# A change to a kernel

A Trainium2 kernel in raw Bass. Each change is traced through the code before it is run; then its result is given, and at the end why.

## The inputs

From the reference program:

~~~python
kernel_name = 'mk_seq_postln_d2_jaxref_r8_7c21d0'
~~~

The reference program's inputs, by name, type and shape:

~~~text
L0_attn_x: float32 [4, 1024, 128]
L0_attn_Wq: float32 [128, 128]
L0_attn_Wk: float32 [128, 128]
L0_attn_Wv: float32 [128, 128]
L0_attn_Wo: float32 [128, 128]
L0_ffn_router_W: float32 [128, 8]
L0_ffn_router_b: float32 [8]
L0_ffn_ln_g: float32 [8, 128]
L0_ffn_ln_b: float32 [8, 128]
L0_ffn_W1: float32 [8, 128, 512]
L0_ffn_b1: float32 [8, 512]
L0_ffn_W2: float32 [8, 512, 128]
L0_ffn_b2: float32 [8, 128]
L1_attn_Wq: float32 [128, 128]
L1_attn_Wk: float32 [128, 128]
L1_attn_Wv: float32 [128, 128]
L1_attn_Wbeta: float32 [128, 16]
L1_attn_b_beta: float32 [16]
L1_attn_Wo: float32 [128, 128]
L1_attn_b_o: float32 [128]
L1_attn_ln_g: float32 [128]
L1_attn_ln_b: float32 [128]
L1_ffn_norm1_w: float32 [128]
L1_ffn_norm2_w: float32 [128]
L1_ffn_wq: float32 [128, 128]
L1_ffn_wk: float32 [128, 128]
L1_ffn_wv: float32 [128, 128]
L1_ffn_wo: float32 [128, 128]
L1_ffn_router_w: float32 [128, 8]
L1_ffn_sh_gate: float32 [128, 256]
L1_ffn_sh_up: float32 [128, 256]
L1_ffn_sh_down: float32 [256, 128]
L1_ffn_e_gate: float32 [8, 128, 256]
L1_ffn_e_up: float32 [8, 128, 256]
L1_ffn_e_down: float32 [8, 256, 128]
~~~

## The kernel

This version passes the check below. Parts that the changes do not touch are left out, as marked.

~~~python
from contextlib import ExitStack
import concourse.bass as bass
from concourse import mybir
F32 = mybir.dt.float32
BF16 = mybir.dt.bfloat16
ALU = mybir.AluOpType
ACT = mybir.ActivationFunctionType
AX = mybir.AxisListType
P = 128
B, T = 4, 1024
NT = T // P
H, HD = 16, 8
G = 4
UPB = H // G
NU = B * UPB
HALF = 512
CH = B * T // HALF
CT = HALF // P
E = 8
# ... lines 20 to 23 left out
SCALE = float(HD) ** -0.5
# ... lines 25 to 37 left out
class Chain:
    def __init__(self, engine, semaphore, base=0):
        self.engine, self.semaphore, self.base, self.k = engine, semaphore, base, 0
# ... lines 41 to 43 left out
    def settle(self):
        self.engine.wait_ge(self.semaphore, self.base + self.k)
# ... lines 46 to 80 left out
def make_rstd(pool, chain, rstd, src, tmp, minus_half, scale, eps, stats_ready, rstd_ready, occasion, passed):
    pool.wait_ge(stats_ready, occasion + 1)
    apart(pool, passed)
    chain.do(pool.tensor_scalar(tmp, src, scale, eps, ALU.mult, ALU.add))
    pool.tensor_tensor(rstd, tmp, minus_half, ALU.pow).then_inc(rstd_ready, 1)
def setup(nc, A, M):
    with ExitStack() as ctx:
        sem = lambda name: new_semaphore(nc, M, "su_" + name)
        sb = lambda name, shape, dt=F32: ctx.enter_context(nc.sbuf_tensor("su_" + name, shape, dt))
# ... lines 90 to 92 left out
        wo_sp = sb("wo_sp", [P, UPB, G, 32])
# ... lines 94 to 117 left out
        def _(sp):
# ... lines 119 to 126 left out
            wo = A["L1_ffn_wo"].rearrange("(g j d) n -> j d g n", j=G, d=HD)
            for j in range(G):
                sp.dma_start(M["wop1"][32 * j:32 * j + HD, :, :], wo[j]).then_inc(placed, 16)
            sp.wait_ge(placed, 16 * (G + 3))
        @block.gpsimd
        def _(pool):
# ... lines 133 to 141 left out
            for t in (M["identF"], M["identB"]):
                ch.mark(pool.affine_select(out=t[:], in_=t[:], compare_op=ALU.not_equal, fill=1.0, base=0,
                                           pattern=[[-1, P]], channel_multiplier=1))
            bf = M["before"][:]
            ch.mark(pool.affine_select(out=bf, in_=bf, compare_op=ALU.is_ge, fill=1.0, base=0,
                                       pattern=[[-1, E], [1, E]], channel_multiplier=0))
            g3 = group[:].rearrange("p (h d) -> p h d", d=HD)
            ch.do(pool.affine_select(out=g3, in_=g3, compare_op=ALU.is_ge, fill=0.0, base=0,
                                     pattern=[[-HD, H], [0, HD]], channel_multiplier=1))
            ch.do(pool.affine_select(out=g3, in_=g3, compare_op=ALU.is_ge, fill=0.0, base=HD - 1,
                                     pattern=[[HD, H], [0, HD]], channel_multiplier=-1))
            low = lambda ap: pool.affine_select(out=ap, in_=ap, compare_op=ALU.is_ge, fill=MASKED, base=0,
                                                pattern=[[1, P]], channel_multiplier=-1)
            high = lambda ap: pool.affine_select(out=ap, in_=ap, compare_op=ALU.is_ge, fill=MASKED, base=0,
# ... lines 156 to 166 left out
        def _(dve):
            dve.wait_ge(weights_in, 16 * NLOAD)
            dve.wait_ge(consts, 3)
            dve.tensor_copy(wo_sp[:, :, :, 0:HD],
                            wo_nat[:].rearrange("p (g j d) -> p g j d", g=UPB, j=G)).then_inc(spread, 1)
# ... lines 172 to 182 left out
        def _(pe):
# ... lines 184 to 195 left out
            pe.wait_ge(placed, 16 * (G + 3))
# ... lines 197 to 200 left out
def read_x(nc, A, M):
    with ExitStack() as ctx:
        sem = lambda name: new_semaphore(nc, M, "rx_" + name)
# ... lines 204 to 209 left out
        def _(sp):
            sp.dma_start(xb[:], x[0]).then_inc(x_in, 16)
            with sp.Fori(1, B) as b:
# ... lines 213 to 217 left out
        def _(dve):
            with dve.Fori(0, B) as b:
# ... lines 220 to 222 left out
        def _(pe):
            with pe.Fori(0, B) as b:
# ... lines 225 to 230 left out
        def _(act):
            act.sem_inc(freed, 1)
            with act.Fori(0, B) as b:
                act.wait_ge(flipped, b + 1)
                act.activation(M["XT"][:, b, :], pt[:].rearrange("p t c -> p (t c)"), ACT.Copy).then_inc(freed, 1)
def project_qkv(nc, M, name, src, w):
    with ExitStack() as ctx:
        sem = lambda n: new_semaphore(nc, M, f"{name}_{n}")
        sb = lambda n, shape, dt=F32: ctx.enter_context(nc.sbuf_tensor(f"{name}_{n}", shape, dt))
# ... lines 240 to 245 left out
        v9 = sb("v9", [P, UPB, NT, G, HD + 1])
# ... lines 247 to 256 left out
        def _(pe):
            with pe.Fori(0, B) as b:
# ... lines 259 to 276 left out
        def _(act):
            act.sem_inc(v_kept, 1)
            with act.Fori(0, B) as b:
                for n in range(2):
                    act.wait_ge(projected, 2 * b + n + 1)
                    act.wait_ge(parts_out, 32 * UPB * b + 1)
                    act.activation(parts[n][:, 0, :], prod[n][:], ACT.Copy).then_inc(first, 1)
                act.wait_ge(v_ready, b + 1)
                act.wait_ge(v_flipped, b + 1)
                act.activation(vT[:], pv[:], ACT.Copy).then_inc(v_kept, 1)
                for n in range(2):
                    act.wait_ge(rest1, 2 * b + n + 3)
                    act.activation(parts[n][:, 1, :], rest[n][:], ACT.Copy).then_inc(second, 1)
        @block.vector
        def _(dve):
            dve.sem_inc(rest1, 2)
            dve.sem_inc(v_stored, 1)
            dve.sem_inc(third, 1)
            with dve.Fori(0, B) as b:
                for n in range(2):
                    dve.wait_ge(first, 2 * b + n + 1)
                    if n == 0:
                        dve.wait_ge(third, 2 * b + 1)
                    dve.tensor_tensor(rest[n][:], prod[n][:], parts[n][:, 0, :], ALU.subtract).then_inc(rest1, 1)
                for n in range(2):
                    dve.wait_ge(second, 2 * b + n + 1)
                    dve.tensor_tensor(parts[n][:, 2, :], rest[n][:], parts[n][:, 1, :],
                                      ALU.subtract).then_inc(third, 1)
                dve.wait_ge(v_flipped, b + 2)
                dve.wait_ge(v_out, b * 16 + 16)
                v = pvt[:].rearrange("p (t g j d) -> p g t j d", t=NT, g=UPB, j=G)
                for g in range(UPB):
                    last = dve.tensor_copy(v9[:, g, :, :, 0:HD], v[:, g])
                last.then_inc(v_stored, 1)
        @block.sync
        def _(sp):
            sp.sem_inc(parts_out, 1)
            sp.sem_inc(v_flipped, 1)
            with sp.Fori(0, B) as b:
                for n in range(2):
                    sp.wait_ge(third, 2 * b + n + 2)
                    apart(sp, M["passed"])
                    for g in range(UPB):
                        rows = slice(32 * g, 32 * g + 32)
                        sp.dma_start(M["parts"][n, b, g].rearrange("i r t -> r i t"),
                                     parts[n][rows, :, :]).then_inc(parts_out, 16)
                sp.wait_ge(v_stored, b + 2)
                apart(sp, M["passed"])
                sp.dma_start(M["v9"].rearrange("(b g) p t j d -> b p g (t j d)", g=UPB)[b],
                             v9[:].rearrange("p g t j d -> p g (t j d)")).then_inc(v_out, 16)
            sp.wait_ge(parts_out, 32 * UPB * B + 1)
            sp.wait_ge(v_out, 16 * B + 16)
def attend(nc, M, name, segments):
    with ExitStack() as ctx:
        sem = lambda n: new_semaphore(nc, M, f"{name}_{n}")
        sb = lambda n, shape, dt=F32: ctx.enter_context(nc.sbuf_tensor(f"{name}_{n}", shape, dt))
        NBUF = 3
        Q = [sb(f"q{i}", [KMAX, G, T], BF16) for i in range(NBUF)]
        K = [sb(f"k{i}", [KMAX, G, T], BF16) for i in range(NBUF)]
        vu = [sb(f"vu{i}", [P, NT, G, HD + 1]) for i in range(NBUF)]
        negmax = [sb(f"negmax{i}", [P, P]) for i in range(NBUF)]
        mparts = sb("mparts", [32, PARTS, P], BF16)
        mrest = sb("mrest", [32, P])
        zero3 = sb("zero3", [PARTS, T], BF16)
        prob = sb("prob", [P, 2, G, T])
        warm = sb("warm", [P, 2])
        sums, minus_one, recip = sb("sums", [P, 32]), sb("minus_one", [P, 32]), sb("recip", [P, T])
        one = [ctx.enter_context(nc.psum_tensor(f"{name}_one{i}", [P, T], F32)) for i in range(2)]
        st = ctx.enter_context(nc.psum_tensor(f"{name}_st", [P, 2, HALF], F32))
        o = ctx.enter_context(nc.psum_tensor(f"{name}_o", [P, T], F32))
        qk_in = [sem(f"qk_in{i}") for i in range(NBUF)]
        clean, clean_pool = sem("clean"), sem("clean_pool")
        one_ready, one_free = sem("one_ready"), sem("one_free")
        max_split, max_in, split_chain = sem("max_split"), sem("max_in"), sem("split_chain")
        st_ready, prob_ready, prob_free = sem("st_ready"), sem("prob_ready"), sem("prob_free")
        v_in = [sem(f"v_in{i}") for i in range(NBUF)]
        o_kept, o_done, sums_in, inverted = sem("o_kept"), sem("o_done"), sem("sums_in"), sem("inverted")
        rsum_out, recip_in = sem("rsum_out"), sem("recip_in")
        block = ctx.enter_context(nc.Block())
        qparts = M["parts"][0].rearrange("b g i (h d) t -> (b g) i d h t", d=HD)
        kparts = M["parts"][1].rearrange("b g i (h d) t -> (b g) i d h t", d=HD)
# ... lines 358 to 363 stand in the diff
            return sum(s[2] for s in segments[r])
        def pieces(r):
            if wide[r] == 2:
                return [(s[0], s[2], [s]) for s in segments[r]]
            return [(0, width(r), segments[r])]
        def scores(pe, dst, left, right, j, r, segs, at):
            for c0, t0, n, masks in segs:
                c = c0 - at
                last = pe.matmul(dst[:, c:c + n], left[:, j, r * P:(r + 1) * P], right[:, j, t0:t0 + n],
                                 start=True, stop=not masks, skip_group_check=True)
                for m, (first, cols, mask, m0) in enumerate(masks):
                    last = pe.matmul(dst[:, c + first:c + first + cols], M["identB"][:], M[mask][:, m0:m0 + cols],
                                     start=False, stop=m == len(masks) - 1, skip_group_check=True)
            return last
        def stage1(pe, buf, k, n, parity, half=None):
            j, r = divmod(k, NT)
            if half != 1:
                pe.wait_ge(one_free, n + 1)
            segs = segments[r] if half is None else segments[r][half:half + 1]
            last = scores(pe, one[parity], Q[buf], K[buf], j, r, segs, 0)
            if half != 0:
                last.then_inc(one_ready, 1)
        def flip_max(pe, buf, n, parity):
            pe.wait_ge(one_free, n + 2)
            pe.transpose(one[parity][:, 0:P], negmax[buf][:], M["identF"][:]).then_inc(one_ready, 2)
        def values(pe, buf, r, part):
            runs = []
            for c0, t0, n, _ in segments[r]:
                cut = min(max(HALF - t0, 0), n)
                if cut:
                    runs.append((c0, t0, cut))
                if n - cut:
                    runs.append((c0 + cut, t0 + cut, n - cut))
            for c0, t0, n in (runs[:1], runs[1:])[part]:
                for j in range(G):
                    last = pe.matmul(o[32 * j:32 * j + HD + 1, t0:t0 + n], vu[buf][:, r, j, :],
                                     prob[:, r % 2, j, c0:c0 + n], start=r == 0, stop=r == NT - 1,
                                     skip_group_check=True)
# ... lines 402 to 432 stand in the diff
                    last.then_inc(st_ready, 1)
                    step += 1
                    if halved:
# ... lines 436 to 452 stand in the diff
            pe.wait_ge(clean, 1 + NBUF)
# ... lines 454 to 480 stand in the diff
            for t in negmax:
                dve.memset(t[:], 0.0).then_inc(clean, 1)
            dve.sem_inc(one_free, 2)
            dve.wait_ge(clean, 1 + NBUF)
            def maxima(buf, n0):
                for k in range(ITEMS):
                    j, r = divmod(k, NT)
                    dve.wait_ge(one_ready, n0 + k + 1)
                    dve.tensor_reduce(negmax[buf][:, k:k + 1], one[k % 2][:, 0:width(r)], AX.X,
                                      ALU.max, negate=True).then_inc(one_free, 1)
            def split_max(v, n):
                chain = Chain(dve, split_chain, v * 3)
                dve.wait_ge(one_ready, n + 2)
                m = one[0][0:32, 0:P]
                chain.do(dve.tensor_copy(mparts[:, 0, :], m))
                chain.do(dve.tensor_tensor(mrest[:], m, mparts[:, 0, :], ALU.subtract))
                dve.sem_inc(one_free, 2)
                chain.do(dve.tensor_copy(mparts[:, 1, :], mrest[:]))
                dve.tensor_tensor(mparts[:, 2, :], mrest[:], mparts[:, 1, :], ALU.subtract).then_inc(max_split, 1)
            maxima(0, 0)
            split_max(0, ITEMS)
            with dve.Fori(0, NU // NBUF) as i:
                for s in range(NBUF):
                    u = i * NBUF + s
                    maxima((s + 1) % NBUF, u * ONE + ONE)
                    dve.wait_ge(max_in, u * 16 * PARTS + 16 * PARTS)
                    split_max(u + 1, u * ONE + ONE + ITEMS)
        @block.gpsimd
        def _(pool):
            for t in Q:
                pool.memset(t[64:96], 0.0).then_inc(clean_pool, 1)
            for t in K:
                pool.memset(t[64:96], 1.0).then_inc(clean_pool, 1)
            pool.memset(zero3[:], 0.0).then_inc(clean_pool, 1)
            pool.wait_ge(clean_pool, 2 * NBUF + 1)
            pool.memset(minus_one[:], -1.0).then_inc(inverted, 1)
            pool.sem_inc(prob_free, 2)
            pool.wait_ge(inverted, 1)
            pool.memset(recip[:], 1.0).then_inc(inverted, 1)
            with pool.Fori(0, NU) as u:
                pool.wait_ge(o_kept, u + 2)
                apart(pool, M["passed"])
                for j in range(G):
                    row = M["OT"][32 * j + HD:32 * j + HD + 1, u, :].rearrange("o (p c) -> o p c", c=32)
                    pool.dma_start(sums[32 * j:32 * j + 32, :], row).then_inc(sums_in, 16)
                pool.wait_ge(sums_in, u * 16 * G + 16 * G)
                pool.tensor_tensor(sums[:], sums[:], minus_one[:], ALU.pow).then_inc(inverted, 1)
                pool.wait_ge(inverted, u + 3)
                rsum = M["rsum"][u].rearrange("j (p c) -> (j p) c", c=32)
                pool.dma_start(rsum, sums[:]).then_inc(rsum_out, 16)
                pool.wait_ge(rsum_out, u * 16 + 16)
                for j in range(G):
                    pool.dma_start(recip[32 * j:32 * j + HD, :],
                                   M["rsum"][u, j].unsqueeze(0).broadcast_to([HD, T])).then_inc(recip_in, 16)
                pool.wait_ge(recip_in, u * 16 * G + 16 * G)
                apart(pool, M["passed"])
                pool.tensor_tensor(M["OT"][:, u, :], M["OT"][:, u, :], recip[:], ALU.mult).then_inc(o_done, 1)
                pool.wait_ge(o_done, u + 1)
        @block.sync
        def _(sp):
            sp.wait_ge(clean_pool, 2 * NBUF + 1)
            def load(v, s):
                for i in range(PARTS):
                    for j in range(PARTS):
                        rows = slice((PARTS * i + j) * HD, (PARTS * i + j + 1) * HD)
                        sp.dma_start(Q[s][rows], qparts[v, i]).then_inc(qk_in[s], 16)
                        sp.dma_start(K[s][rows], kparts[v, j]).then_inc(qk_in[s], 16)
                sp.dma_start(Q[s][KROWS:KROWS + PARTS],
                             zero3[:].unsqueeze(1).broadcast_to([PARTS, G, T])).then_inc(qk_in[s], 16)
                sp.dma_start(vu[s][:], M["v9"][v]).then_inc(v_in[s], 16)
            def send_max(v, s):
                sp.wait_ge(max_split, v + 1)
                for i in range(PARTS):
                    row = Q[s][KROWS + i:KROWS + i + 1].rearrange("o h (r a) -> o (h r) a", a=P)
                    sp.dma_start(row, mparts[:, i, :]).then_inc(max_in, 16)
            for v in range(NBUF):
                load(v, v)
            send_max(0, 0)
            with sp.Fori(0, NU // NBUF - 1) as i:
                for s in range(NBUF):
                    send_max(i * NBUF + s + 1, (s + 1) % NBUF)
                    sp.wait_ge(prob_free, i * (NBUF * NT) + (s + 1) * NT + 2)
                    apart(sp, M["passed"])
                    load(i * NBUF + NBUF + s, s)
            u = NU - 1 - NBUF
            send_max(u + 1, (u + 1) % NBUF)
            sp.wait_ge(prob_free, (u + 1) * NT + 2)
            load(NU - 1, (NU - 1) % NBUF)
            for v in range(u + 2, NU):
                send_max(v, v % NBUF)
def project_out(nc, M, name, wop, last_layer):
    with ExitStack() as ctx:
        sem = lambda n: new_semaphore(nc, M, f"{name}_{n}")
        sb = lambda n, shape, dt=F32: ctx.enter_context(nc.sbuf_tensor(f"{name}_{n}", shape, dt))
# ... lines 575 to 587 left out
        def _(pe):
            with pe.Fori(0, B) as b:
# ... lines 590 to 612 left out
        def _(act):
# ... lines 614 to 617 left out
            with act.Fori(0, B) as b:
# ... lines 619 to 625 left out
                if last_layer:
                    act.activation(M["HT"][:, b, :], ph[:], ACT.Copy, scale=M["norm"][:, 1:2]).then_inc(ht_kept, 1)
# ... lines 628 to 630 left out
        def _(dve):
            dve.sem_inc(y_made, 1)
            PER = 3 if last_layer else 4
            with dve.Fori(0, B) as b:
# ... lines 635 to 654 left out
        def _(pool):
            pool.sem_inc(x_stored, 1)
            with pool.Fori(0, B) as b:
# ... lines 658 to 668 left out
def route(nc, M, name, src, layer):
    TT = B * NT
    with ExitStack() as ctx:
        sem = lambda n: new_semaphore(nc, M, f"{name}_{n}")
        sb = lambda n, shape, dt=F32: ctx.enter_context(nc.sbuf_tensor(f"{name}_{n}", shape, dt))
        xs = sb("xs", [P, T])
        logits, expd, prob = sb("logits", [P, TT, E]), sb("expd", [P, TT, E]), sb("prob", [P, TT, E])
# ... lines 676 to 683 left out
        def _(act):
            act.sem_inc(judged, 1)
            with act.Fori(0, B) as b:
                act.wait_ge(judged, b + 1)
                act.activation(xs[:], src[:, b, :], ACT.Copy).then_inc(staged, 1)
            for n in range(1 + layer):
                act.wait_ge(shifted, n + 1)
                act.activation(expd[:], expd[:], ACT.Exp).then_inc(exped, 1)
        @block.tensor
        def _(pe):
            with pe.Fori(0, B) as b:
# ... lines 695 to 701 left out
        def _(dve):
            dve.sem_inc(kept, 1)
            lb = logits[:].rearrange("p (b t) e -> p b t e", b=B)
            with dve.Fori(0, B) as b:
# ... lines 706 to 721 left out
            if layer == 1:
                dve.wait_ge(exped, 1)
                divide(prob[:])
                shift(prob)
                judge = prob
# ... lines 727 to 730 left out
            ch.do(dve.tensor_tensor(cmp2[:], cmp2[:], M["before"][:].unsqueeze(1).broadcast_to([P, TT, E, E]),
                                    ALU.mult))
# ... lines 733 to 739 left out
def experts(nc, A, M, name, layer, out):
# ... lines 741 to 743 left out
    with ExitStack() as ctx:
        sem = lambda n: new_semaphore(nc, M, f"{name}_{n}")
        sb = lambda n, shape, dt=F32: ctx.enter_context(nc.sbuf_tensor(f"{name}_{n}", shape, dt))
# ... lines 747 to 761 left out
        py = [ctx.enter_context(nc.psum_tensor(f"{name}_py{i}", [P, CT, P], F32)) for i in range(2)]
# ... lines 763 to 791 left out
        def _(sp):
# ... lines 793 to 798 left out
            else:
                with sp.Fori(0, CH) as c:
# ... lines 801 to 805 left out
        def _(pool):
# ... lines 807 to 809 left out
            with pool.Fori(0, CH) as c:
# ... lines 811 to 820 left out
        def _(pe):
# ... lines 822 to 846 left out
            with pe.Fori(0, CH) as c:
# ... lines 848 to 866 left out
        def _(act):
# ... lines 868 to 870 left out
            with act.Fori(0, CH) as c:
# ... lines 872 to 889 left out
        def _(dve):
# ... lines 891 to 920 left out
            with dve.Fori(0, CH) as c:
# ... lines 922 to 948 left out
def scan_layer(nc, M, name):
    with ExitStack() as ctx:
        sem = lambda n: new_semaphore(nc, M, f"{name}_{n}")
        sb = lambda n, shape, dt=F32: ctx.enter_context(nc.sbuf_tensor(f"{name}_{n}", shape, dt))
# ... lines 953 to 966 left out
        def _(pe):
            with pe.Fori(0, B) as b:
# ... lines 969 to 984 left out
        def _(act):
            act.sem_inc(ht_kept, 1)
            with act.Fori(0, B) as b:
# ... lines 988 to 992 left out
                act.activation(M["HT"][:, b, :], ph[:], ACT.Copy, scale=M["norm"][:, 0:1]).then_inc(ht_kept, 1)
        @block.gpsimd
        def _(pool):
            pool.sem_inc(x_stored, 1)
            with pool.Fori(0, B) as b:
# ... lines 998 to 1011 left out
        def _(dve):
            dve.sem_inc(y_made, 1)
            PER = 9
            with dve.Fori(0, B) as b:
# ... lines 1016 to 1028 left out
                wide = lambda m: m[:].unsqueeze(1).broadcast_to([P, NT, P])
                ch.do(dve.tensor_tensor(z[:], z[:], wide(M["lng"]), ALU.mult))
                ch.do(dve.tensor_tensor(z[:], z[:], wide(M["lnb"]), ALU.add))
# ... lines 1032 to 1039 left out
def build(nc, A, out, stop=99):
    TT = B * NT
    with ExitStack() as ctx:
        shapes = dict(
            X=[P, B, NT, P], OT=[P, NU, T], HT=[P, B, T],
# ... lines 1045 to 1051 left out
        M["v9"] = nc.dram_tensor("v9", [NU, P, NT, G, HD + 1], F32, kind="Internal").ap()
        M["parts"] = nc.dram_tensor("parts", [2, B, UPB, PARTS, 32, T], BF16, kind="Internal").ap()
        M["rsum"] = nc.dram_tensor("rsum", [NU, G, T], F32, kind="Internal").ap()
# ... lines 1055 to 1102 left out
~~~

## The check

Each version is built for the chip and then run in the instruction-level simulator with its race detector on. The run must end, and the outputs must be finite and agree with the reference within bounds. A version can fail by a data race, a semaphore race, a deadlock, NaN or inf, wrong values, a read of memory that it has not written, or a refusal by the build. The simulator fills memory that was never written with NaN and refuses most reads of bytes that still belong to an earlier tile.

## Change 1, to the kernel above

~~~diff
--- before.py
+++ after.py
@@ -358,6 +358,7 @@
         QK_LOADS = 16 * (2 * PARTS * PARTS + 1)
         ITEMS = G * NT
         ONE = ITEMS + 2
+        LOOPS = NU // NBUF - 1
         wide = [len([s for s in row if s[2] > 1]) for row in segments]
         STEPS = G * sum(wide)
         def width(r):
@@ -402,31 +403,29 @@
             if part == (1 if len(runs) > 1 else 0):
                 last.then_inc(prob_free, 1)
         AHEAD = 3
-        SLOTS = ITEMS - 5
+        FLIP = ITEMS - AHEAD - 1
         halved = all(w == 2 for w in wide)
-        def pe_unit(pe, u, buf, v_loaded, next_loaded):
-            after = (buf + 1) % NBUF
+        loaded = lambda i, m: i + m // NBUF + 1
+        def pe_unit(pe, i, m):
+            u = NBUF * i + m
+            left = NU - 1 - u if isinstance(u, int) else 2
+            buf = m % NBUF
             base = ONE * u + ONE
-            issued = 0
+            issued = 2 * AHEAD
             def issue(upto):
                 nonlocal issued
-                while next_loaded is not None and issued < min(upto, 2 * ITEMS):
-                    k = issued // 2
-                    if halved:
-                        stage1(pe, after, k, base + k, k % 2, issued % 2)
-                        issued += 1
-                    else:
-                        stage1(pe, after, k, base + k, k % 2)
-                        issued += 2
-            if next_loaded is not None:
-                pe.wait_ge(qk_in[after], next_loaded)
-            issue(2 * AHEAD)
+                while issued < upto:
+                    nxt = 1 if issued < 2 * ITEMS else 2
+                    k = issued // 2 if nxt == 1 else issued // 2 - ITEMS
+                    if nxt <= left:
+                        stage1(pe, (buf + nxt) % NBUF, k, base + (nxt - 1) * ONE + k, k % 2,
+                               issued % 2 if halved else None)
+                    issued += 1 if halved else 2
             pe.wait_ge(max_in, 16 * PARTS * u + 16 * PARTS)
-            pe.wait_ge(v_in[buf], v_loaded)
             step = 0
-            for i in range(ITEMS):
-                r, j = divmod(i, G)
-                due = AHEAD + 1 + i * (ITEMS - AHEAD) // SLOTS
+            for item in range(ITEMS):
+                r, j = divmod(item, G)
+                due = AHEAD + 1 + item * (FLIP + 1) // FLIP if item <= FLIP else AHEAD + 1 + item
                 for n_piece, (c0, n, segs) in enumerate(pieces(r)):
                     pe.wait_ge(prob_ready, STEPS * u + step + 1)
                     last = scores(pe, st[:, step % 2, :], K[buf], Q[buf], j, r, segs, c0)
@@ -436,17 +435,23 @@
                         issue(2 * due + ((-1, 1), (0, 0))[j % 2][n_piece])
                     elif n_piece == 0:
                         issue(2 * due)
-                if i == ITEMS - 4 and next_loaded is not None:
-                    flip_max(pe, after, base + ITEMS, 0)
+                if item == FLIP:
+                    issue(2 * ITEMS)
+                    if left:
+                        flip_max(pe, (buf + 1) % NBUF, base + ITEMS, 0)
+                    if left > 1:
+                        pe.wait_ge(qk_in[(buf + 2) % NBUF], QK_LOADS * loaded(i, m + 2))
+                if j % 2 == 1 and r == 0 and m:
+                    if j == 1:
+                        pe.wait_ge(prob_ready, STEPS * u + 2)
+                    values(pe, (buf - 1) % NBUF, NT - 1, j // 2)
                 if j % 2 == 1 and r >= 1:
                     if r == 1 and j == 1:
                         pe.wait_ge(o_kept, u + 1)
+                        pe.wait_ge(v_in[buf], 16 * loaded(i, m))
                     if j == 1:
                         pe.wait_ge(prob_ready, STEPS * u + G * sum(wide[:r]) + 2)
                     values(pe, buf, r - 1, j // 2)
-            pe.wait_ge(prob_ready, STEPS * u + STEPS + 2)
-            for part in range(2):
-                values(pe, buf, NT - 1, part)
         @block.tensor
         def _(pe):
             pe.wait_ge(qk_in[0], QK_LOADS)
@@ -454,27 +459,48 @@
             for k in range(ITEMS):
                 stage1(pe, 0, k, k, k % 2)
             flip_max(pe, 0, ITEMS, 0)
-            with pe.Fori(0, NU // NBUF) as i:
-                for s in range(NBUF):
-                    pe_unit(pe, i * NBUF + s, s, i * 16 + 16, i * QK_LOADS + QK_LOADS * (1 if s < NBUF - 1 else 2))
-            pe_unit(pe, NU - 1, (NU - 1) % NBUF, 16 * (NU // NBUF) + 16, None)
+            pe.wait_ge(qk_in[1], QK_LOADS)
+            for k in range(AHEAD):
+                stage1(pe, 1, k, ONE + k, k % 2)
+            pe_unit(pe, 0, 0)
+            with pe.Fori(0, LOOPS) as i:
+                for m in range(1, 1 + NBUF):
+                    pe_unit(pe, i, m)
+            for m in range(1, 1 + NBUF):
+                pe_unit(pe, LOOPS, m)
+            pe.wait_ge(prob_ready, STEPS * NU + 2)
+            for part in range(2):
+                values(pe, (NU - 1) % NBUF, NT - 1, part)
         @block.scalar
         def _(act):
             act.activation(warm[:], M["norm"][:], ACT.Exp)
             act.sem_inc(prob_ready, 2)
             act.sem_inc(o_kept, 1)
-            with act.Fori(0, NU) as u:
-                step = 0
-                for r in range(NT):
+            def exponentials(u, item):
+                r, j = divmod(item, G)
+                step = G * sum(wide[:r]) + j * wide[r]
+                if j == 0:
                     act.wait_ge(prob_free, u * NT + r + 1)
-                    for j in range(G):
-                        for c0, n, _ in pieces(r):
-                            act.wait_ge(st_ready, u * STEPS + step + 1)
-                            act.activation(prob[:, r % 2, j, c0:c0 + n], st[:, step % 2, 0:n], ACT.Exp,
-                                           scale=SCALE).then_inc(prob_ready, 1)
-                            step += 1
+                for c0, n, _ in pieces(r):
+                    act.wait_ge(st_ready, u * STEPS + step + 1)
+                    act.activation(prob[:, r % 2, j, c0:c0 + n], st[:, step % 2, 0:n], ACT.Exp,
+                                   scale=SCALE).then_inc(prob_ready, 1)
+                    step += 1
+            def keep(u):
                 act.wait_ge(prob_free, u * NT + NT + 2)
                 act.activation(M["OT"][:, u, :], o[:], ACT.Copy).then_inc(o_kept, 1)
+            START = G + 1
+            for item in range(START):
+                exponentials(0, item)
+            with act.Fori(0, NU - 1) as u:
+                for item in range(START, ITEMS):
+                    exponentials(u, item)
+                for item in range(START):
+                    exponentials(u + 1, item)
+                keep(u)
+            for item in range(START, ITEMS):
+                exponentials(NU - 1, item)
+            keep(NU - 1)
         @block.vector
         def _(dve):
             dve.memset(o[:], 0.0).then_inc(clean, 1)
~~~

### Trace

1. The diff, hunk by hunk.
- Constant `LOOPS = NU // NBUF - 1`.
- `pe_unit` takes `(i, m)`. `FLIP` replaces `SLOTS`, `issue` now runs into unit u+2, and `due` has a new formula. This touches `one`, `one_free`, `one_ready`, Q, K.
- The flip is now at `item == FLIP`, the same item 28 as before, and is followed by a `qk_in` wait for u+2. The last `values` of a unit moves into the next unit's r=0. The `v_in` wait moves to r=1, j=1.
- The tensor block gains a prologue of three unit 1 items, unit 0 alone, `Fori(0, LOOPS)`, three tail units and a final `values`.
- The scalar block is skewed by `START` = 5 items, with `keep(u)` after the next unit's first five.

2. Numbers: NU = 4·4 = 16, NBUF = 3, LOOPS = 5-1 = 4, ITEMS = 32, ONE = 34, AHEAD = 3, FLIP = 28. Unit 0 runs alone, the loop gives u = 3i+m = 1..12, and the tail gives 13, 14, 15. `left` is 15 for u=0, 2 in the loop, and 2, 1, 0 in the tail. Every unit appears once.

3. Do the load counts match? `loaded(i, m)` = i + m//3 + 1. Unit 3 (i=0, m=3) gives 2, the second load of slot 0. Unit 15 (i=4, m=3) gives 6; slot 0 receives units 0, 3, 6, 9, 12, 15, six loads. `qk_in[(buf+2)%3]` with `loaded(i, m+2)` follows the same rule, and unit 1 is covered by `pe.wait_ge(qk_in[1], QK_LOADS)`. The counts agree.

4. Can the load of u+3 overwrite `vu[buf]` while delayed `values` of unit u still read it? SP waits for `prob_free` ≥ (u+1)·8+2. Eight increments come per unit, and the eighth of unit u is attached to the moved `values(..., NT - 1, ...)` in unit u+1. That value with the 2 from Pool is reached only after this last reader. The slot is protected. The load is needed at item 28 of unit u+1, after that matmul at item 3, so no cycle arises here.

5. Is the scalar skew live? At unit u+1, item 4, ACT waits for `prob_free` ≥ (u+1)·8+2, which PE supplies at item 3. ACT then runs item 4 and `keep(u)`. PE waits for `o_kept` ≥ u+2 at item 5 (the code's `u + 1` with its own u), after its scores for items 4 and 5 are in the queue ahead. `st_ready` for item 4 has been given. This order works. `prob[:, 0]` for the next unit's r=0 waits for (u+1)·8+1, the end of `values` r=6, and r=1 waits for the end of r=7. `o` is restarted with start=True only after `o_kept`. These accesses are ordered.

6. The `one` protocol: `dve.sem_inc(one_free, 2)` starts it at 2, each reduction adds 1, and `split_max` adds 2 after reading the flipped maxima. A full unit adds 34. `stage1` at index n waits for `one_free` ≥ n+1; `flip_max` at n waits for n+2. `split_max` needs `one_ready` ≥ n+2, and only `flip_max` supplies the last 2.

7. Does `issue` stay on unit u+1 until the flip is queued? The former loop capped it: `issued < min(upto, 2 * ITEMS)`. The new loop has only `while issued < upto`, and at 64 it turns to `nxt = 2`. The flip comes after the pieces loop of item 28, so `upto` must not exceed 64 within that item's pieces.

8. Evaluation of `due = AHEAD + 1 + item * (FLIP + 1) // FLIP if item <= FLIP else AHEAD + 1 + item`:
- item 0: 4 + 0 = 4.
- item 14: 4 + 406//28 = 4 + 14 = 18.
- item 27: 4 + 783//28 = 4 + 27 = 31.
- item 28: 4 + 812//28 = 4 + 29 = 33.
- item 29: 33; item 31: 35, i.e. 70 = 64 + 6, matching the carried `issued = 2 * AHEAD`.
At item 28 the value 33 is above ITEMS = 32.

9. Item 28 of unit 0, halved case: r=7, j=0. Item 27 left `issued` = 62. Piece 0 calls `issue(2*33 - 1)` = `issue(65)`. The loop issues 62 and 63 (k=31), then at 64 takes nxt=2, k=0. `left` is 15, so `stage1` runs on slot 2 with half 0 and n = base + 34 = 68. Since half is not 1, PE executes `pe.wait_ge(one_free, 69)`. In the other case, `issue(66)` at `n_piece == 0` reaches the same call with half None and the same wait.

10. Can `one_free` reach 69? Initial 2, unit 0 gives 34, unit 1's 32 reductions give 32: total 68. The next 2 come from `split_max(1, 66)`, which waits for `one_ready` ≥ 68. PE has given 34 + 32 = 66, and the missing 2 are attached to `flip_max(pe, 1, base + 32, 0)`, which sits behind the waiting `stage1` in PE's program. PE waits for DVE and DVE waits for PE.

11. Could another increment break the circle? The printed additions to `one_free` are the initial 2, the reductions and `split_max`. The Trainium skill's PSUM and TensorE pages say that matmuls start and complete in program order and that only LDWEIGHTS is pulled ahead; the flip is a transpose in that same stream, so it cannot pass the wait. The following `issue(2 * ITEMS)` before the flip is harmless but too late. The new `qk_in` wait for u+2 also stands after the flip, so this early `stage1` would read slot 2 of K and Q without that wait, but its own `one_free` wait blocks before any read.

12. Weighing: loads, `values`, `o`, `prob` and the scalar skew are ordered. The early entry into unit u+2 at item 28 is certain on every schedule, in the first unit of the first `attend`, and it blocks before the unguarded read of slot 2 can occur. The forecast is that PE stops at `one_free` ≥ 69 with the count at 68, DVE stops at `one_ready` ≥ 68 with the count at 66, and the run never ends.

Verdict before the run: it deadlocks (chance of passing: 4 in 100).

### Result

The version deadlocked.

~~~text
DeadlockException: Deadlock detected!
simulate(): machine quiescent with 15 timeline(s) still parked — deadlock:
  Core 0: DVE waits for PE, PE waits for DVE.
  The program has branches, so an instruction said to be still to come may never run.
  Core 0: DVE is stuck at I-4205 (TensorCopy, kernel.py:521): att0_one_ready (Sem131) is 66 and must be >= 68. PE I-1017 (Matmult, kernel.py:376) would add 1, but comes 3 instructions after I-1014, where PE is stuck; 165 more instructions would add to it.
  Core 0: PE is stuck at I-1014 (Matmult, kernel.py:373): att0_one_free (Sem132) is 68 and must be >= 69. DVE I-4070 (TensorReduce, kernel.py:515) adds 1 on each pass of its loop, and DVE is stuck in that loop at I-4205; 98 more instructions would add to it.
  Core 0: SP is stuck at I-4718 (DMACopy, kernel.py:
~~~

## Trying a fix

Steps 9 and 10 found this fault: PE at `att0_one_free` 68 of 69 is the early `stage1` of item 28, and DVE at `att0_one_ready` 66 of 68 is `split_max`, awaiting the unissued flip. `issue` needs its cap through `FLIP`; lowering `due` alone leaves piece 1's 65. The SP line is cut.

~~~diff
--- before.py
+++ after.py
@@ -415,5 +415,5 @@
             def issue(upto):
                 nonlocal issued
-                while issued < upto:
+                while issued < (upto if item > FLIP else min(upto, 2 * ITEMS)):
                     nxt = 1 if issued < 2 * ITEMS else 2
                     k = issued // 2 if nxt == 1 else issued // 2 - ITEMS
~~~

Through item 28 `issued` stops at 64, so the flip and the `qk_in` wait precede unit u+2. The flip needs `one_free` at base + 34, which the 32 reductions supply; `split_max` then gives base + 36 for the next items. Items 29 to 31 bring `issued` to 70, which matches the carried six. The chief risk is a hidden race in the skewed `values` or loads, or one resting on left-out lines; their counts come out ordered, so a pass is expected. Chance of passing: 88 in 100.

The patched version passed the check.

The pass confirms that the run ends once `issue` is capped through `FLIP`; the patched version was not run on a chip. The patch cures the fault. It gives up only the `stage1` calls of unit u+2 that item 28 made ahead of the flip, a place where they could not run, and keeps the run-ahead from item 29 on. The `due` line still gives 33 at item 28, which the cap makes harmless, and `issue(2 * ITEMS)` finds nothing left to issue. The fix's remark that lowering `due` alone leaves 65 holds only for a `due` of 32 at item 28: with 31 the second piece asks for 63, and `issue(2 * ITEMS)` then stops at 64, ahead of the flip.

## Why change 1 failed

An engine must not wait, ahead of an instruction in its own stream, for a count that depends on that instruction. The wait counts come from the code, and the order from the TensorE page of the Trainium skill: matmuls stay in program order. Before the change, `min(upto, 2 * ITEMS)` kept `issue` to the 32 items of unit u+1. A chip would hang as well.

The trace in hindsight. Steps 8 to 10 decided it, and the message bears out their counts. The result does not test step 11's side remark, the read of slot 2 of K and Q ahead of its `qk_in` wait: the `one_free` wait blocks first, so that read is not run. The patched version does not have it, since the cap keeps `nxt` = 2 behind that wait. Steps 3 to 5 on loads, `prob`, `o` and the skewed `keep` fit the pass of the patched version, which leaves those lines alone.

To carry over. When a run-ahead issue loop loses its cap and may cross into the next unit, compute its bound at the item where the handover instruction is issued, in both the halved and the whole case, and check that no later-unit wait that depends on the handover precedes it in the same engine's stream.
